# Final scale-and-store pass over batch 1 split into two half-tile pieces per slot, across its loads, scaling and stores

A Trainium2 kernel in raw Bass, reviewed for correctness before it was run.

## The reference

~~~python
import numpy as np
import jax
import jax.numpy as jnp
def _softmax(x, axis=-1):
    return jax.nn.softmax(x, axis=axis)
def _gelu(x):
    return jax.nn.gelu(x, approximate=True)
def _silu(x):
    return jax.nn.silu(x)
def _sigmoid(x):
    return jax.nn.sigmoid(x)
def _layernorm(x, axis=-1, eps=1e-5):
    m = jnp.mean(x, axis=axis, keepdims=True)
    v = jnp.var(x, axis=axis, keepdims=True)
    return (x - m) / jnp.sqrt(v + eps)
def _scatter_add(tgt, idx, src, axis=0):
    return tgt.at[idx].add(src)
def _segment_sum(src, seg, n):
    return jax.ops.segment_sum(src, seg, n)
kernel_name = 'mk_conv_preact_d1_conv_nchw512_e91004'
def setup_inputs(seed: int = 0):
    np.random.seed(seed)
    _w = jnp.asarray
    def _rec_inputs():
        import jax
        import jax.numpy as jnp
        _gk = jax.random.key(seed)
        x = -7.109e-05 + 0.9999 * jax.random.normal(jax.random.fold_in(_gk, 1), (2, 512, 256, 256), jnp.float32)
        return x
    x = _rec_inputs()
    def _L0_conv_setup():
        import jax, jax.numpy as jnp
        import numpy as np
        B, C, H, W = (2, 512, 256, 256)
        EPS = 1e-05
        def _dwconv(x, k):
            return jax.lax.conv_general_dilated(x, k, window_strides=(1, 1), padding='VALID', dimension_numbers=('NCHW', 'OIHW', 'NCHW'), feature_group_count=x.shape[1])
        def _bn_relu(y, gamma, beta):
            m = jnp.mean(y, axis=(0, 2, 3), keepdims=True)
            v = jnp.var(y, axis=(0, 2, 3), keepdims=True)
            yn = (y - m) * jax.lax.rsqrt(v + EPS)
            return jax.nn.relu(yn * gamma.reshape(1, -1, 1, 1) + beta.reshape(1, -1, 1, 1))
        key = jax.random.key(seed)
        ks = jax.random.split(key, 11)
        inp = {'x': jax.random.normal(ks[0], (B, C, H, W), dtype=jnp.float32), 'w1': jax.random.normal(ks[1], (C, 1, H, 1), dtype=jnp.float32) * 0.05, 'w2': jax.random.normal(ks[2], (C, 1, 1, W), dtype=jnp.float32) * 0.05, 'g1': jax.random.uniform(ks[3], (C,), dtype=jnp.float32) + 0.5, 'b1': jax.random.normal(ks[4], (C,), dtype=jnp.float32) * 0.1, 'g2': jax.random.uniform(ks[5], (C,), dtype=jnp.float32) + 0.5, 'b2': jax.random.normal(ks[6], (C,), dtype=jnp.float32) * 0.1, 'lw1': jax.random.normal(ks[7], (2 * C, C), dtype=jnp.float32) * 0.02, 'lb1': jax.random.normal(ks[8], (2 * C,), dtype=jnp.float32) * 0.02, 'lw2': jax.random.normal(ks[9], (C, 2 * C), dtype=jnp.float32) * 0.02, 'lb2': jax.random.normal(ks[10], (C,), dtype=jnp.float32) * 0.02}
        return inp
    _L0_conv_all = _L0_conv_setup()
    _L0_conv_in = {k: v for k, v in _L0_conv_all.items() if k in ('w1', 'w2', 'g1', 'b1', 'g2', 'b2', 'lw1', 'lb1', 'lw2', 'lb2', )}
    del _L0_conv_all
    return {
        "x": x,
        "L0_conv_w1": _L0_conv_in["w1"],
        "L0_conv_w2": _L0_conv_in["w2"],
        "L0_conv_g1": _L0_conv_in["g1"],
        "L0_conv_b1": _L0_conv_in["b1"],
        "L0_conv_g2": _L0_conv_in["g2"],
        "L0_conv_b2": _L0_conv_in["b2"],
        "L0_conv_lw1": _L0_conv_in["lw1"],
        "L0_conv_lb1": _L0_conv_in["lb1"],
        "L0_conv_lw2": _L0_conv_in["lw2"],
        "L0_conv_lb2": _L0_conv_in["lb2"],
    }
def reference(x, L0_conv_w1, L0_conv_w2, L0_conv_g1, L0_conv_b1, L0_conv_g2, L0_conv_b2, L0_conv_lw1, L0_conv_lb1, L0_conv_lw2, L0_conv_lb2):
    import jax
    import jax.numpy as jnp
    def _L0_conv_ref(x, w1, w2, g1, b1, g2, b2, lw1, lb1, lw2, lb2):
        import jax, jax.numpy as jnp
        import numpy as np
        B, C, H, W = (2, 512, 256, 256)
        EPS = 1e-05
        def _dwconv(x, k):
            return jax.lax.conv_general_dilated(x, k, window_strides=(1, 1), padding='VALID', dimension_numbers=('NCHW', 'OIHW', 'NCHW'), feature_group_count=x.shape[1])
        def _bn_relu(y, gamma, beta):
            m = jnp.mean(y, axis=(0, 2, 3), keepdims=True)
            v = jnp.var(y, axis=(0, 2, 3), keepdims=True)
            yn = (y - m) * jax.lax.rsqrt(v + EPS)
            return jax.nn.relu(yn * gamma.reshape(1, -1, 1, 1) + beta.reshape(1, -1, 1, 1))
        b, c, h, w = x.shape
        xl1 = _bn_relu(_dwconv(x, w1), g1, b1)
        xl2 = _bn_relu(_dwconv(x, w2), g2, b2)
        dot_cb = jnp.einsum('bck,bck->cb', xl1[:, :, 0, :], xl2[:, :, :, 0])
        num = dot_cb.reshape(b, c)
        num = num @ lw1.T + lb1
        num = num @ lw2.T + lb2
        num = jax.nn.softmax(num, axis=1)
        return x * num[:, :, None, None]
    def _gn(v, G=32, eps=1e-5):
        B_, C_, H_, W_ = v.shape
        g = v.reshape(B_, G, C_ // G, H_, W_)
        m = jnp.mean(g, axis=(2, 3, 4), keepdims=True)
        s = jnp.var(g, axis=(2, 3, 4), keepdims=True)
        return ((g - m) / jnp.sqrt(s + eps)).reshape(v.shape)
    def _ln_c(v, eps=1e-6):
        m = jnp.mean(v, axis=1, keepdims=True)
        s = jnp.var(v, axis=1, keepdims=True)
        return (v - m) / jnp.sqrt(s + eps)
    def _ln_t(v, eps=1e-5):
        m = jnp.mean(v, axis=-1, keepdims=True)
        s = jnp.var(v, axis=-1, keepdims=True)
        return (v - m) / jnp.sqrt(s + eps)
    def _to_tokens(v):
        B_, C_, H_, W_ = v.shape
        return v.reshape(B_, C_, H_ * W_).transpose(0, 2, 1)
    def _from_tokens(t, like):
        B_, C_, H_, W_ = like.shape
        return t.transpose(0, 2, 1).reshape(B_, C_, H_, W_)
    x = x + _L0_conv_ref(_gn(x), L0_conv_w1, L0_conv_w2, L0_conv_g1, L0_conv_b1, L0_conv_g2, L0_conv_b2, L0_conv_lw1, L0_conv_lb1, L0_conv_lw2, L0_conv_lb2)
    return x
_drawn_inputs = setup_inputs
def setup_inputs(seed=0):
    import zlib
    import numpy as np
    out = dict(_drawn_inputs(seed))
    spreads = {}
    factors = {'L0_conv_w1': 3.719,
     'L0_conv_w2': 181.262,
     'L0_conv_g1': 8.0,
     'L0_conv_b1': 17.115,
     'L0_conv_b2': 8.0,
     'L0_conv_lb1': 200.0,
     'L0_conv_lb2': 200.0,
     'L0_conv_g2': 8.0}
    for name, (base, spread) in spreads.items():
        noise = np.random.default_rng([zlib.crc32(name.encode()), seed]).standard_normal(out[name].shape)
        drawn = base * np.exp(spread * noise) if base else spread * noise
        out[name] = jnp.asarray(drawn.astype(out[name].dtype))
    for name, factor in factors.items():
        out[name] = (out[name] * factor).astype(out[name].dtype)
    return out
~~~

## The kernel before

This version passed the check below.

Parts that the change does not touch are left out, as marked.

~~~python
import concourse.bass as bass
from concourse import mybir
from contextlib import ExitStack
P = 128
B, C, H, W = 2, 512, 256, 256
G = 32
CG = C // G
E = P // CG
JR = H // E
JH = JR // 2
UNITS = 2 * G
S = 9
HALF = JH * W
QG = 4
Q = G // QG
GB = P // CG
HID = 2 * C
HT = HID // P
CT = C // P
GROUP_N = CG * H * W
BN_N = B * W
EPS = 1e-5
POOL_ROWS = 3
DVE_ROWS = JH - POOL_ROWS
SET = 4
SETS = 4
LEFT = 32
FIRST = UNITS // 2
FG = G // 2
FQ = Q // 2
RING3 = 19
KEPT = 4
HELD = 5
REWORK = FIRST - KEPT
AHEAD = 3
REWORK_AT = [u for u in range(FIRST + 1, UNITS - 4) if u not in (FIRST + 9, FIRST + 18)]
LAST_ORDER = list(range(UNITS - HELD, UNITS)) + list(range(UNITS - HELD))
def slot_of(u, b):
    if u < RING3:
        return u % 3 + 4 * b
    if u < FIRST:
        return u % 4 + 4 * b
    if b == 0:
        return u % 4
    return 8 if u == UNITS - 3 else 4 + u % 2 + 2 * (u >= UNITS - 2)
def rework_slot(r):
    return (8, 6, 7)[r % AHEAD]
def last_slot(i):
    return (5, 4, 8, 6, 7, 0, 1, 2, 3)[i % S]
LOADS = [[] for _ in range(S)]
STORES = [[] for _ in range(S)]
for _u in range(FIRST):
    for _b in range(B):
        LOADS[slot_of(_u, _b)].append(("x", _u, _b))
for _u in range(FIRST, UNITS):
    for _b in range(B):
        LOADS[slot_of(_u, _b)].append(("x", _u, _b))
for _r in range(REWORK):
    LOADS[rework_slot(_r)].insert(len(LOADS[rework_slot(_r)]) - 1, ("re", _r))
    STORES[rework_slot(_r)].append(("re", _r))
for _u in range(FIRST - KEPT, UNITS):
    STORES[slot_of(_u, 0)].append(("x", _u, 0))
for _i in range(UNITS):
    if _i >= HELD:
        LOADS[last_slot(_i)].append(("last", _i))
    STORES[last_slot(_i)].append(("last", _i))
def landed(slot, key):
    return 16 * (LOADS[slot].index(key) + 1)
def written(slot, key):
    return 16 * (STORES[slot].index(key) + 1)
def conv_preact(nc, x, w1, w2, g1, b1, g2, b2, w2_rows, lw1, lb1, lw2, lb2, out):
    f32 = mybir.dt.float32
    bf16 = mybir.dt.bfloat16
    ALU = mybir.AluOpType
    ACT = mybir.ActivationFunctionType
    AX = mybir.AxisListType
    x_v = x.rearrange("b (g c) (e j) w -> g (c e) b (j w)", c=CG, e=E)
    out_v = out.rearrange("b (g c) (e j) w -> g (c e) b (j w)", c=CG, e=E)
    with ExitStack() as ctx:
        def sb(name, shape, dt=f32):
            return ctx.enter_context(nc.sbuf_tensor(name, shape, dt))
        def pb(name):
            return ctx.enter_context(nc.psum_tensor(name, [P, 512], f32))
        def sem(name):
            return ctx.enter_context(nc.semaphore(name))
        xs = sb("xs", [P, S, HALF])
        lw1_sb = xs[:, 3].rearrange("p (t o k) -> p t o k", t=CT, o=HT)
        lw2_sb = xs[:, 7].rearrange("p (o c) -> p o c", o=HT)
        taps = sb("taps", [P, 2, JR, 2 * CG])
        w1_sb = sb("w1_sb", [P, G, JR])
        w2_c = sb("w2_c", [P, CT, W])
        w2_copy = sb("w2_copy", [P, 2, W])
        spread = sb("spread", [P, GB, P])
        prod = sb("prod", [P, B, POOL_ROWS, W])
        tree = sb("tree", [P, 2, B, POOL_ROWS, LEFT])
        mul_junk = sb("mul_junk", [P, 2, SET, W], mybir.dt.float8e5)
        sq_junk = sb("sq_junk", [P, HALF], mybir.dt.float8e5)
        mixed = sb("mixed", [P, CT, C])
        z = sb("z", [P, 2, B * W])
# ... lines 100 to 141 left out
        prob_g = sb("prob_g", [P, G])
        scale = sb("scale", [P, B, G])
        shift = sb("shift", [P, B, G])
        ps_w2 = [pb("ps_w2_0"), pb("ps_w2_1")]
        ps_part = [pb("ps_part0"), pb("ps_part1")]
# ... lines 147 to 149 left out
        ps_l = pb("ps_l")
        x_loaded = [sem(f"x_loaded{s}") for s in range(S)]
        x_stored = [sem(f"x_stored{s}") for s in range(S)]
        w1_loaded, w2_loaded, w2c_loaded, small_loaded = (
            sem(n) for n in ("w1_loaded", "w2_loaded", "w2c_loaded", "small_loaded"))
# ... lines 155 to 170 left out
        part_copied = sem("part_copied")
        folded = sem("folded")
        y2_turned = sem("y2_turned")
        lw1_turned, lw1_copied = sem("lw1_turned"), sem("lw1_copied")
        mixed_ready, mixed_copied = sem("mixed_ready"), sem("mixed_copied")
        bias_done, bias_copied = sem("bias_done"), sem("bias_copied")
        moments_ready = sem("moments_ready")
        var_ready, rstd_ready = sem("var_ready"), sem("rstd_ready")
        off_ready, z_done = sem("off_ready"), sem("z_done")
        bn_ready, affine_ready, relu_done = sem("bn_ready"), sem("affine_ready"), sem("relu_done")
        dots_ready, logits_ready = sem("dots_ready"), sem("logits_ready")
        exp_asked, exp_done = sem("exp_asked"), sem("exp_done")
        prob_ready, prob_turned, prob_copied, prob_spread, prob_taken = (
            sem(n) for n in ("prob_ready", "prob_turned", "prob_copied", "prob_spread", "prob_taken"))
        coefs_ready = sem("coefs_ready")
        scaled_first, scaled_kept, reworked, scaled_last = (
            sem(n) for n in ("scaled_first", "scaled_kept", "reworked", "scaled_last"))
        block = ctx.enter_context(nc.Block())
        def bc(ap, n):
            return ap.unsqueeze(len(ap.shape)).to_broadcast(list(ap.shape) + [n])
        def stage(q, n):
            return 16 * q + n
        def batch_of(g):
            return g // QG if g < FG else FQ + g - FG
        def quad_of_batch(k):
            if k < FQ:
                return k
            g = FG + k - FQ
            if g == G - 1:
                return Q - 1
            return g // QG - 1 if g % QG == 0 and g > FG else None
        def part_of(u):
            return slice((u % 2) * HALF, (u % 2 + 1) * HALF)
        @block.sync
        def _(sp):
            def free_of_statistics(u, b):
                sp.wait_ge(rows_done, SETS * (2 * u + b + 1))
                sp.wait_ge(squared, 2 * u + b + 1)
                if u < FIRST:
                    sp.wait_ge(multiplied, 2 * u + b + 1)
                sp.wait_ge(pe_read_x, u + 1)
            def load(u, b):
                s = slot_of(u, b)
                n = LOADS[s].index(("x", u, b))
                if n == 0 and s in (3, 7):
                    sp.wait_ge(mixed_copied, CT)
                    sp.wait_ge(bias_copied, 1)
                elif n:
                    before = LOADS[s][n - 1]
                    if before in STORES[s]:
                        sp.wait_ge(x_stored[s], written(s, before))
                    else:
                        free_of_statistics(before[1], before[2])
                sp.dma_start(xs[:, s, :], x_v[u // 2, :, b, part_of(u)]).then_inc(x_loaded[s], 16)
            def load_again(r):
                s = rework_slot(r)
                if r >= AHEAD:
                    sp.wait_ge(x_stored[s], written(s, ("re", r - AHEAD)))
                elif r:
                    free_of_statistics(FIRST - 3 + r, 1)
                sp.dma_start(xs[:, s, :], x_v[r // 2, :, 0, part_of(r)]).then_inc(x_loaded[s], 16)
            sp.dma_start(w2_c[:], w2_rows.rearrange("(t p) w -> p t w", p=P)).then_inc(w2c_loaded, 16)
            load(0, 0)
            sp.dma_start(w1_sb[:], w1).then_inc(w1_loaded, 16)
            load(0, 1)
            load(1, 0)
            load(1, 1)
            sp.dma_start(w2_sb, w2).then_inc(w2_loaded, 16)
            for i, v in enumerate((g1, b1, g2, b2)):
                sp.dma_start(affine_in[:, i], v.unsqueeze(0).to_broadcast([GB, CG, G])).then_inc(small_loaded, 16)
            sp.dma_start(lb1_sb[:], lb1).then_inc(small_loaded, 16)
            sp.dma_start(bias[:], lb2).then_inc(small_loaded, 16)
            load(2, 0)
            load(2, 1)
            sp.dma_start(lw1_sb.rearrange("p (t b) o k -> p t b (o k)", b=B),
                         lw1.rearrange("(t p b) o -> p t b o", p=P, b=B)).then_inc(lw1_loaded, 16)
            sp.dma_start(lw2_sb, lw2.rearrange("(o p) c -> p o c", p=P)).then_inc(lw2_loaded, 16)
            for u in range(3, FIRST):
                for b in range(B):
                    load(u, b)
            load_again(0)
            load(FIRST, 1)
            load(FIRST + 1, 1)
            load_again(1)
            load_again(2)
            for i in range(0, KEPT, 2):
                u = FIRST - KEPT + i
                sp.wait_ge(scaled_first, i // 2 + 1)
                sp.dma_start(out_v[u // 2, :, 0, part_of(u)], xs[:, slot_of(u, 0), :]
                             ).then_inc(x_stored[slot_of(u, 0)], 16)
            for u in range(FIRST, UNITS):
                load(u, 0)
                if u >= FIRST + 2:
                    load(u, 1)
                if u + 1 in REWORK_AT:
                    load_again(AHEAD + REWORK_AT.index(u + 1))
            for i in range(HELD, UNITS):
                s, u = last_slot(i), LAST_ORDER[i]
                if i < S:
                    sp.wait_ge(x_stored[s], written(s, ("x", UNITS - S + i, 0)))
                else:
                    sp.wait_ge(x_stored[s], written(s, ("last", i - S)))
                sp.dma_start(xs[:, s, :], x_v[u // 2, :, 1, part_of(u)]).then_inc(x_loaded[s], 16)
            for s in range(S):
                sp.wait_ge(x_stored[s], 16 * len(STORES[s]))
        @block.gpsimd
        def _(pool):
            n = [0]
            def then_wait(ins):
                n[0] += 1
                ins.then_inc(pool_step, 1)
                pool.wait_ge(pool_step, n[0])
            def select(t, pattern, base, mult, op, fill):
                return nc.gpsimd.affine_select(out=t, in_=t, compare_op=op, fill=fill, base=base,
                                               pattern=pattern, channel_multiplier=mult)
            then_wait(nc.gpsimd.memset(spread[:], 0.0))
            then_wait(select(spread[:].rearrange("p g (c e) -> p g c e", e=E),
                             [[-CG, GB], [-1, CG], [0, E]], 0, 1, ALU.not_equal, 1.0))
            pool.sem_inc(masks_built, 1)
            then_wait(nc.gpsimd.memset(own[:], 1.0))
            then_wait(select(own[:], [[-E, CG]], 0, 1, ALU.is_ge, 0.0))
            then_wait(select(own[:], [[E, CG]], E - 1, -1, ALU.is_ge, 0.0))
            def build(g):
                qp = g // QG % 2
                if g % QG < 2:
                    nc.gpsimd.tensor_copy(taps[:, g % 2, :, CG * (1 - qp):CG * (2 - qp)],
                                          own[:].unsqueeze(1).to_broadcast([P, JR, CG]))
                nc.gpsimd.tensor_tensor(
                    taps[:, g % 2, :, CG * qp:CG * (qp + 1)], own[:].unsqueeze(1).to_broadcast([P, JR, CG]),
                    bc(w1_sb[:, g, :], CG), ALU.mult).then_inc(taps_ready, 1)
            pool.wait_ge(w1_loaded, 16)
            build(0)
            build(1)
            then_wait(nc.gpsimd.memset(own2[:], 0.0))
            then_wait(nc.gpsimd.tensor_copy(own2[:, 0, 0:CG], own[:]))
            then_wait(nc.gpsimd.tensor_copy(own2[:, 1, CG:2 * CG], own[:]))
# ... lines 307 to 316 left out
            def tree_unit(u):
                g = u // 2
                for b in range(B):
                    s = slot_of(u, b)
                    pool.wait_ge(x_loaded[s], landed(s, ("x", u, b)))
                    if b == 0:
                        pool.wait_ge(w2_copied, g + 1)
                        if u:
                            pool.wait_ge(tree_done, 2 * u)
                    nc.gpsimd.tensor_tensor(
                        prod[:, b], xs[:, s, DVE_ROWS * W:].rearrange("p (r w) -> p r w", w=W),
                        w2_copy[:, g % 2].unsqueeze(1).to_broadcast([P, POOL_ROWS, W]), ALU.mult
                    ).then_inc(multiplied, 1)
                for b in range(B):
                    pool.wait_ge(multiplied, 2 * u + b + 1)
                    nc.gpsimd.tensor_tensor(prod[:, b, :, 0:128], prod[:, b, :, 0:128], prod[:, b, :, 128:256],
                                            ALU.add).then_inc(added, 1)
                for b in range(B):
                    pool.wait_ge(added, 4 * u + b + 1)
                    nc.gpsimd.tensor_tensor(prod[:, b, :, 0:64], prod[:, b, :, 0:64], prod[:, b, :, 64:128],
                                            ALU.add).then_inc(added, 1)
                if u >= 2:
                    pool.wait_ge(y2_done, u - 1)
                for b in range(B):
                    pool.wait_ge(added, 4 * u + 2 + b + 1)
                    nc.gpsimd.tensor_tensor(tree[:, u % 2, b], prod[:, b, :, 0:32], prod[:, b, :, 32:64],
                                            ALU.add).then_inc(tree_done, 1)
            def group_factors(k):
                q = quad_of_batch(k)
                if k < FQ:
                    r, m, width = rstd_a[:, k], nmr_a[:, k], QG * B + B
                else:
                    r, m, width = rstd_b[:, k - FQ], nmr_b[:, k - FQ], (B if q is None else 2 * B)
                pool.wait_ge(var_ready, k + 1)
                def factors(cols):
                    then_wait(nc.gpsimd.tensor_tensor(r[:, cols], var[:, cols], minus_half[:, cols], ALU.pow))
                    return nc.gpsimd.tensor_tensor(m[:, cols], nmean[:, cols], r[:, cols], ALU.mult)
                def offsets():
                    if q:
                        pool.wait_ge(z_done, 4 * q)
                    nc.gpsimd.tensor_tensor(
                        off[:], m[:, width - B:width].unsqueeze(1).to_broadcast([P, 2, B]),
                        bc(tap_sum[:, q % 2, :, q // 2], B), ALU.mult).then_inc(off_ready, 1)
                if k < FQ:
                    then_wait(factors(slice(width - B, width)))
                    offsets()
                    factors(slice(0, width - B)).then_inc(rstd_ready, 1)
                else:
                    factors(slice(0, width)).then_inc(rstd_ready, 1)
                    if q is not None:
                        pool.wait_ge(rstd_ready, k + 1)
                        offsets()
            def channel_factors(q):
                pool.wait_ge(bn_ready, q + 1)
                then_wait(nc.gpsimd.tensor_tensor(bn_var[:], bn_mv[:, :, 1], eps[:], ALU.add))
                then_wait(nc.gpsimd.tensor_tensor(bn_rstd[:], bn_var[:], minus_half[:, 0:2], ALU.pow))
                if q:
                    pool.wait_ge(relu_done, 2 * q)
                then_wait(nc.gpsimd.tensor_tensor(bn_a[:], bn_rstd[:], affine[:, :, 0, q], ALU.mult))
                then_wait(nc.gpsimd.tensor_tensor(bn_m[:], bn_mv[:, :, 0], bn_a[:], ALU.mult))
                nc.gpsimd.tensor_tensor(bn_b[:], affine[:, :, 1, q], bn_m[:], ALU.subtract).then_inc(affine_ready, 1)
            def setup(u):
# ... lines 379 to 416 left out
        def _(pe):
# ... lines 418 to 424 left out
            def convolve(u):
# ... lines 426 to 431 left out
                for b in range(B):
                    pe.wait_ge(x_loaded[s[b]], landed(s[b], ("x", u, b)))
                for j in range(JH):
                    a = j % 4
# ... lines 436 to 588 left out
        def _(act):
            def square(u, b):
                s = slot_of(u, b)
                act.wait_ge(x_loaded[s], landed(s, ("x", u, b)))
                if u or b:
                    act.wait_ge(squared, 2 * u + b)
                nc.scalar.activation(sq_junk[:], xs[:, s, :], ACT.Square,
                                     accum_out=sq_sum[:, u % 2, u // 2, b:b + 1], saturate=False).then_inc(squared, 1)
            def copy_w2(g):
                act.wait_ge(w2_ready, g + 1)
                if g >= 2:
                    act.wait_ge(multiplied, 4 * (g - 1))
                nc.scalar.activation(w2_copy[:, g % 2], ps_w2[g % 2][:, 0:W], ACT.Identity
                                     ).then_inc(w2_copied, 1)
            def copy_parts(g):
                act.wait_ge(pe_read_x, 2 * (g + 1))
                if g >= 2:
                    act.wait_ge(folded, g - 1)
                for b in range(B):
                    nc.scalar.activation(y_part[:, g % 2, b * W:(b + 1) * W], ps_part[g % 2][:, b * W:(b + 1) * W],
                                         ACT.Identity, accum_out=y_sum[:, g, b:b + 1]).then_inc(part_copied, 1)
            def copy_lw1(o):
                act.wait_ge(lw1_turned, o + 1)
                for d in range(2):
                    nc.scalar.activation(
# ... lines 614 to 616 left out
            def copy_mixed(t):
                act.wait_ge(mixed_ready, t + 1)
                nc.scalar.activation(mixed[:, t, :], ps_l[:], ACT.Identity).then_inc(mixed_copied, 1)
            def copy_bias():
                act.wait_ge(bias_done, 1)
                nc.scalar.activation(bias[:], ps_l[0:1, :], ACT.Identity).then_inc(bias_copied, 1)
            def normalise(q):
                r = rstd_a[:, q, QG * B:] if q < FQ else rstd_b[
                    :, (QG * (q + 1) if q < Q - 1 else G - 1) - FG, B:2 * B]
                act.wait_ge(off_ready, q + 1)
                act.wait_ge(folded, QG * (q + 1))
                act.wait_ge(y2_turned, q + 1)
                if q:
                    act.wait_ge(dots_ready, 2 * q)
                if q == FQ:
                    act.wait_ge(prob_turned, 1)
                for i, y in enumerate((ps_y1, ps_y2)):
                    for b in range(B):
                        nc.scalar.activation(z[:, i, b * W:(b + 1) * W], y[:, b * W:(b + 1) * W], ACT.Identity,
                                             scale=r[:, b:b + 1], bias=off[:, i, b:b + 1]).then_inc(z_done, 1)
            def rectify(q):
                act.wait_ge(affine_ready, q + 1)
                for i, to in enumerate((z[:, 0], ps_y2[:])):
                    nc.scalar.activation(to, z[:, i], ACT.Relu, scale=bn_a[:, i:i + 1],
                                         bias=bn_b[:, i:i + 1]).then_inc(relu_done, 1)
            def exponential(row):
                act.wait_ge(exp_asked, row + 1)
                nc.scalar.activation(prob, ps_l[0:1, :], ACT.Exp, bias=neg_max[:], accum_out=exp_sum[:]
                                     ).then_inc(exp_done, 1)
            def scaled_by_act(s, g, done, count):
                nc.scalar.activation(xs[:, s, :], xs[:, s, :], ACT.Identity,
                                     scale=scale[:, 0, g:g + 1], bias=shift[:, 0, g:g + 1]).then_inc(done, 1)
                act.wait_ge(done, count)
            def store(u, b, s):
                act.dma_start(out_v[u // 2, :, b, part_of(u)], xs[:, s, :]).then_inc(x_stored[s], 16)
            def rework(r):
                s = rework_slot(r)
                act.wait_ge(x_loaded[s], landed(s, ("re", r)))
                scaled_by_act(s, r // 2, reworked, r + 1)
                store(r, 0, s)
            def store_first(u):
                act.wait_ge(scaled_first, u - FIRST + 1 + KEPT // 2)
                store(u, 0, slot_of(u, 0))
            copy_w2(0)
            for u in range(FIRST):
# ... lines 662 to 677 left out
                            rectify(q)
            copy_parts(FG - 1)
            normalise(FQ - 1)
            rectify(FQ - 1)
            exponential(0)
            act.wait_ge(coefs_ready, 1)
            for i in range(1, KEPT, 2):
                u = FIRST - KEPT + i
                scaled_by_act(slot_of(u, 0), u // 2, scaled_kept, i // 2 + 1)
                store(u, 0, slot_of(u, 0))
            for r in range(AHEAD):
                rework(r)
            for u in range(FIRST, UNITS):
                for b in range(B):
                    square(u, b)
                    if b == 0 and u % 2 == 0 and u > FIRST:
                        store_first(u - 2)
                        store_first(u - 1)
                    if b == 0 and u in REWORK_AT:
                        rework(AHEAD + REWORK_AT.index(u))
                    if b and u % 2:
                        copy_parts(u // 2)
                    for q in range(FQ, Q - 1):
                        if 2 * u + b == stage(q, 23):
                            normalise(q)
                        if 2 * u + b == stage(q, 27):
                            rectify(q)
            normalise(Q - 1)
            store_first(UNITS - 2)
            rectify(Q - 1)
            store_first(UNITS - 1)
            exponential(1)
            for i, u in enumerate(LAST_ORDER):
                act.wait_ge(scaled_last, i + 1)
                store(u, 1, last_slot(i))
        @block.vector
        def _(dve):
            n = [0]
            def then_wait(ins):
                n[0] += 1
                ins.then_inc(dve_step, 1)
                dve.wait_ge(dve_step, n[0])
            def setup(h):
                if h == 1:
                    dve.wait_ge(w1_loaded, 16)
                    dve.wait_ge(w2_loaded, 16)
                    for i, w in enumerate((w1_sb[:], w2_sb)):
                        last = nc.vector.tensor_reduce(tap_part[:, i], w, AX.X, ALU.add)
                    last.then_inc(taps_summed, 1)
                if h == 3:
                    dve.wait_ge(filter_sums, 1)
                    nc.vector.tensor_copy(tap_sum[:].rearrange("p d i h -> p (d i h)"), ps_m[:, 0:2 * Q]
                                          ).then_inc(filter_copied, 1)
                if h == 6:
                    dve.wait_ge(masks_built, 3)
                    nc.vector.tensor_reduce(same[:], spread[:].rearrange("p l m -> p m l"), AX.X, ALU.add)
                    nc.vector.tensor_reduce(row_mask[:], sum_rows[:].rearrange("p d a c -> p d (a c)"), AX.X, ALU.add)
                    nc.vector.tensor_reduce(
                        affine[:].rearrange("p i k q -> p (i k q)"),
                        affine_in[:].rearrange("p i (q a) -> p (i q) a", a=QG), AX.X, ALU.add
                    ).then_inc(masks_summed, 1)
            sets = [0]
            def multiply_rows(u, b):
                g, s = u // 2, slot_of(u, b)
                dve.wait_ge(x_loaded[s], landed(s, ("x", u, b)))
                if u % 2 == 0 and b == 0:
                    if g < FG:
                        dve.wait_ge(w2_copied, g + 1)
                    else:
                        dve.wait_ge(w2_ready, g + 1)
                    if g % QG == 0 and g >= 2 * QG:
                        dve.wait_ge(y2_turned, g // QG - 1)
                rows = DVE_ROWS if u < FIRST else JH
                for first in range(0, rows, SET):
                    if sets[0] >= 2:
                        dve.wait_ge(rows_done, sets[0] - 1)
                    for j in range(first, min(first + SET, rows)):
                        row = (u % 2) * JH + j
                        last = nc.vector.scalar_tensor_tensor(
                            out=mul_junk[:, sets[0] % 2, j - first, :], in0=xs[:, s, j * W:(j + 1) * W], scalar=1.0, saturate=False,
                            in1=ps_w2[g % 2][:, 0:W], op0=ALU.mult, op1=ALU.mult,
                            accum_out=y2s[:, g % (2 * QG), b, row:row + 1])
                    last.then_inc(rows_done, 1)
                    sets[0] += 1
            def finish_rows(u):
                first = (u % 2) * JH + DVE_ROWS
                dve.wait_ge(tree_done, 2 * (u + 1))
                nc.vector.tensor_reduce(y2s[:, u // 2 % (2 * QG), :, first:first + POOL_ROWS], tree[:, u % 2],
                                        AX.X, ALU.add).then_inc(y2_done, 1)
            def group_moments(k):
                if k < FQ:
                    width = QG * B + B
                else:
                    width = B if quad_of_batch(k) is None else 2 * B
                dve.wait_ge(moments_ready, k + 1)
                if k:
                    dve.wait_ge(rstd_ready, k)
                then_wait(nc.vector.tensor_scalar(nmean[:, 0:width], ps_m[:, 0:width], -1.0, None, ALU.mult))
                then_wait(nc.vector.scalar_tensor_tensor(
                    out=var[:, 0:width], in0=ps_m[:, 0:width], scalar=1.0, in1=nmean[:, 0:width],
                    op0=ALU.mult, op1=ALU.mult))
                then_wait(nc.vector.tensor_tensor(ps_m[:, 64:64 + width], ps_m[:, width:2 * width], var[:, 0:width],
                                                  ALU.add))
                nc.vector.tensor_scalar(var[:, 0:width], ps_m[:, 64:64 + width], 0.0, EPS, ALU.max, ALU.add
                                        ).then_inc(var_ready, 1)
            def channel_moments(q):
                if q:
                    dve.wait_ge(affine_ready, q)
                for i in range(2):
                    dve.wait_ge(z_done, 4 * q + 2 * (i + 1))
                    last = nc.vector.bn_stats(bn_st[:, i], z[:, i])
                then_wait(last)
                for i in range(2):
                    last = nc.vector.bn_aggr(bn_mv[:, i], bn_st[:, i])
                last.then_inc(bn_ready, 1)
            def dot_products(q):
                dve.wait_ge(relu_done, 2 * (q + 1))
                for b in range(B):
                    nc.vector.scalar_tensor_tensor(
# ... lines 797 to 799 left out
            def softmax(row):
                dve.wait_ge(logits_ready, row + 1)
                nc.vector.reduce_max(neg_max[:], ps_l[0:1, :], AX.X, negate=True).then_inc(exp_asked, 1)
                dve.wait_ge(exp_done, row + 1)
                nc.vector.reciprocal(exp_sum[:], exp_sum[:]).then_inc(prob_ready, 1)
                dve.wait_ge(prob_turned, row + 1)
                nc.vector.tensor_tensor(prob_m[:], ps_y1[:, 0:CT].unsqueeze(1).to_broadcast([P, GB, CT]),
                                        bc(block_mask[:], CT), ALU.mult).then_inc(prob_copied, 1)
                dve.wait_ge(prob_spread, row + 1)
            p_of_group = ps_m[:, 0:G].rearrange("p (l t) -> p t l", t=CT)
            def coefficients_first_half(row):
                p_a = p_of_group[:, 0:CT // 2].rearrange("p t (q a) -> p t q a", a=QG)
                views = [t[:, row, 0:FG].rearrange("p (t q a) -> p t q a", t=CT // 2, a=QG) for t in (scale, shift)]
                facts = [t[:, :, row:QG * B:B].rearrange("p (t q) a -> p t q a", t=CT // 2) for t in (rstd_a, nmr_a)]
                for t in range(CT // 2):
                    nc.vector.tensor_tensor(views[0][:, t], facts[0][:, t], p_a[:, t], ALU.mult)
                    last = nc.vector.tensor_tensor(views[1][:, t], facts[1][:, t], p_a[:, t], ALU.mult)
                return last
            def coefficients_second_half(row):
                views = [t[:, row, FG:].rearrange("p (t l) -> p t l", l=GB) for t in (scale, shift)]
                facts = [t[:, :, row].rearrange("p (t l) -> p t l", l=GB) for t in (rstd_b, nmr_b)]
                nc.vector.tensor_tensor(views[0], facts[0], p_of_group[:, CT // 2:], ALU.mult)
                return nc.vector.tensor_tensor(views[1], facts[1], p_of_group[:, CT // 2:], ALU.mult)
            def scaled_by_dve(s, b, g):
                return nc.vector.tensor_scalar(xs[:, s, :], xs[:, s, :], scale[:, b, g:g + 1], shift[:, b, g:g + 1],
                                               ALU.mult, ALU.add)
            def coefficients_of_group(g):
                dve.wait_ge(rstd_ready, batch_of(g) + 1)
                k = g - FG
                nc.vector.tensor_scalar(scale[:, 0, g:g + 1], rstd_b[:, k, 0:1], prob_g[:, g:g + 1], 1.0,
                                        ALU.mult, ALU.add)
                then_wait(nc.vector.tensor_scalar(shift[:, 0, g:g + 1], nmr_b[:, k, 0:1], prob_g[:, g:g + 1], None,
                                                  ALU.mult))
            def scale_first(u):
                scaled_by_dve(slot_of(u, 0), 0, u // 2).then_inc(scaled_first, 1)
            for u in range(FIRST):
                for b in range(B):
# ... lines 837 to 852 left out
            then_wait(coefficients_first_half(0))
            nc.vector.tensor_scalar(scale[:, 0, 0:FG], scale[:, 0, 0:FG], 1.0, None, ALU.add).then_inc(coefs_ready, 1)
            nc.vector.tensor_copy(prob_g[:].rearrange("p (t l) -> p t l", l=GB), p_of_group).then_inc(prob_taken, 1)
            dve.wait_ge(coefs_ready, 1)
            for i in range(0, KEPT, 2):
                scale_first(FIRST - KEPT + i)
            dve.wait_ge(prob_taken, 1)
            for u in range(FIRST, UNITS):
                for b in range(B):
                    multiply_rows(u, b)
                    if b and u % 2 and u < UNITS - 1:
                        g = u // 2
                        group_moments(batch_of(g))
                        coefficients_of_group(g)
                        scale_first(u - 1)
                        scale_first(u)
                    for q in range(FQ, Q - 1):
                        if 2 * u + b == stage(q, 24):
                            channel_moments(q)
                        if 2 * u + b == stage(q, 28):
                            dot_products(q)
            group_moments(batch_of(G - 1))
            coefficients_of_group(G - 1)
            scale_first(UNITS - 2)
            channel_moments(Q - 1)
            scale_first(UNITS - 1)
            dot_products(Q - 1)
            softmax(1)
            coefficients_first_half(1)
            then_wait(coefficients_second_half(1))
            then_wait(nc.vector.tensor_scalar(scale[:, 1], scale[:, 1], 1.0, None, ALU.add))
            for i, u in enumerate(LAST_ORDER):
                s = last_slot(i)
                if i >= HELD:
                    dve.wait_ge(x_loaded[s], landed(s, ("last", i)))
                scaled_by_dve(s, 1, u // 2).then_inc(scaled_last, 1)
def kernel(**inputs):
    import numpy as np
    import concourse.bacc as bacc
    from concourse.bass_utils import run_bass_kernel_spmd
    a = {k.replace("L0_conv_", ""): np.asarray(v) for k, v in inputs.items()}
    def by_partition(w):
        return w.reshape(G, CG, E, -1).transpose(1, 2, 0, 3).reshape(P, G, -1)
    laid = {
        "x": a["x"],
        "w1": by_partition(a["w1"].reshape(C, H)),
        "w2": by_partition(a["w2"].reshape(C, W)),
        **{n: a[n].reshape(G, CG).T for n in ("g1", "b1", "g2", "b2")},
        "w2_rows": a["w2"].reshape(C, W),
        "lw1": a["lw1"].T, "lb1": a["lb1"].reshape(HT, P).T,
        "lw2": a["lw2"].T, "lb2": a["lb2"].reshape(1, C),
    }
    nc = bacc.Bacc("TRN2", target_bir_lowering=False, num_devices=1)
    arrays, args = {}, []
    for name, v in laid.items():
        arrays[f"in_{name}"] = np.ascontiguousarray(v)
        args.append(nc.dram_tensor(f"in_{name}", v.shape, mybir.dt.from_np(v.dtype), kind="ExternalInput").ap())
    out = nc.dram_tensor("out_0", (B, C, H, W), mybir.dt.float32, kind="ExternalOutput").ap()
    conv_preact(nc, *args, out)
    r = run_bass_kernel_spmd(nc, [arrays], core_ids=[0])
    return r.results[0]["out_0"]
~~~

## The change

The last pass multiplies and shifts every batch-1 half-tile and writes it out, moving each 4096-column tile as at most one load, one vector instruction and one store. This version cuts each tile into `CUTS = 2` pieces of 2048 columns. The store of the first piece can then start while the second is still being scaled, and the next load into a slot can start when only its half has been stored. The load and store ledgers get one entry per piece, so the semaphore thresholds still come from `landed` and `written`.

~~~diff
--- before.py
+++ after.py
@@ -32,8 +32,10 @@
 KEPT = 4
 HELD = 5
 REWORK = FIRST - KEPT
 AHEAD = 3
+CUTS = 2
+CUT = HALF // CUTS
 REWORK_AT = [u for u in range(FIRST + 1, UNITS - 4) if u not in (FIRST + 9, FIRST + 18)]
 LAST_ORDER = list(range(UNITS - HELD, UNITS)) + list(range(UNITS - HELD))
 def slot_of(u, b):
     if u < RING3:
@@ -60,11 +62,12 @@
     STORES[rework_slot(_r)].append(("re", _r))
 for _u in range(FIRST - KEPT, UNITS):
     STORES[slot_of(_u, 0)].append(("x", _u, 0))
 for _i in range(UNITS):
-    if _i >= HELD:
-        LOADS[last_slot(_i)].append(("last", _i))
-    STORES[last_slot(_i)].append(("last", _i))
+    for _c in range(CUTS):
+        if _i >= HELD:
+            LOADS[last_slot(_i)].append(("last", _i, _c))
+        STORES[last_slot(_i)].append(("last", _i, _c))
 def landed(slot, key):
     return 16 * (LOADS[slot].index(key) + 1)
 def written(slot, key):
     return 16 * (STORES[slot].index(key) + 1)
@@ -200,8 +203,10 @@
                 return Q - 1
             return g // QG - 1 if g % QG == 0 and g > FG else None
         def part_of(u):
             return slice((u % 2) * HALF, (u % 2 + 1) * HALF)
+        def cut(u, c):
+            return slice((u % 2) * HALF + c * CUT, (u % 2) * HALF + (c + 1) * CUT)
         @block.sync
         def _(sp):
             def free_of_statistics(u, b):
                 sp.wait_ge(rows_done, SETS * (2 * u + b + 1))
@@ -265,13 +270,14 @@
                 if u + 1 in REWORK_AT:
                     load_again(AHEAD + REWORK_AT.index(u + 1))
             for i in range(HELD, UNITS):
                 s, u = last_slot(i), LAST_ORDER[i]
-                if i < S:
-                    sp.wait_ge(x_stored[s], written(s, ("x", UNITS - S + i, 0)))
-                else:
-                    sp.wait_ge(x_stored[s], written(s, ("last", i - S)))
-                sp.dma_start(xs[:, s, :], x_v[u // 2, :, 1, part_of(u)]).then_inc(x_loaded[s], 16)
+                for c in range(CUTS):
+                    if i < S:
+                        sp.wait_ge(x_stored[s], written(s, ("x", UNITS - S + i, 0)))
+                    else:
+                        sp.wait_ge(x_stored[s], written(s, ("last", i - S, c)))
+                    sp.dma_start(xs[:, s, cut(0, c)], x_v[u // 2, :, 1, cut(u, c)]).then_inc(x_loaded[s], 16)
             for s in range(S):
                 sp.wait_ge(x_stored[s], 16 * len(STORES[s]))
         @block.gpsimd
         def _(pool):
@@ -707,10 +713,12 @@
             rectify(Q - 1)
             store_first(UNITS - 1)
             exponential(1)
             for i, u in enumerate(LAST_ORDER):
-                act.wait_ge(scaled_last, i + 1)
-                store(u, 1, last_slot(i))
+                s = last_slot(i)
+                for c in range(CUTS):
+                    act.wait_ge(scaled_last, CUTS * i + c + 1)
+                    act.dma_start(out_v[u // 2, :, 1, cut(u, c)], xs[:, s, cut(0, c)]).then_inc(x_stored[s], 16)
         @block.vector
         def _(dve):
             n = [0]
             def then_wait(ins):
@@ -882,11 +890,14 @@
             then_wait(coefficients_second_half(1))
             then_wait(nc.vector.tensor_scalar(scale[:, 1], scale[:, 1], 1.0, None, ALU.add))
             for i, u in enumerate(LAST_ORDER):
                 s = last_slot(i)
-                if i >= HELD:
-                    dve.wait_ge(x_loaded[s], landed(s, ("last", i)))
-                scaled_by_dve(s, 1, u // 2).then_inc(scaled_last, 1)
+                g = u // 2
+                for c in range(CUTS):
+                    if i >= HELD:
+                        dve.wait_ge(x_loaded[s], landed(s, ("last", i, c)))
+                    nc.vector.tensor_scalar(xs[:, s, cut(0, c)], xs[:, s, cut(0, c)], scale[:, 1, g:g + 1],
+                                            shift[:, 1, g:g + 1], ALU.mult, ALU.add).then_inc(scaled_last, 1)
 def kernel(**inputs):
     import numpy as np
     import concourse.bacc as bacc
     from concourse.bass_utils import run_bass_kernel_spmd
~~~

## The check

The check is the build for the chip, then a run in the instruction-level simulator with its race detector on. The run must end, and the outputs must be finite and agree with the reference within bounds. The ways it can end:

A. it passes
B. a data race: two accesses to the same memory (SBUF, PSUM or DRAM) that nothing orders, a PSUM bank conflict among them
C. a semaphore race: a wait that different increments can meet, or an increment or clear that is not ordered with a wait and can change what the wait sees
D. deadlock or hang: instructions wait on each other for ever, whether the build finds the cycle, the simulator stops, or the run times out
E. NaN or inf turns up in an output or on the way
F. wrong values: finite, but they differ from the reference by more than the check allows
G. a read of memory that was never written or still holds another tile's data, or an access out of bounds
H. the build refuses the kernel: no space, an operand or instruction that the hardware rules do not allow, or a check of the builder such as low-precision accumulation
I. the chip stops the program with an error

## The review, before the run

Only the last pass changes. The risk lies in its three semaphore families, `x_loaded[s]`, `x_stored[s]` and `scaled_last`.

**Shapes and indices.** `HALF` is 16 × 256 = 4096, so `CUT` is 2048. `cut(0, c)` gives columns 0–2047 and 2048–4095 of the slot. `cut(u, c)` adds `(u % 2) * HALF` on the DRAM side. The pieces tile the old range exactly, and each DMA moves 128 partitions of 8 KiB. Safe.

**`scaled_last`.** DVE increments it 64 × 2 = 128 times in program order. ACT waits for `CUTS * i + c + 1`, which runs from 1 to 128. One in-order engine makes every increment, so each threshold names one instruction. Safe.

**Ledger counts.** The module loop appends pieces in the order in which the engines issue them. The tail wait `16 * len(STORES[s])` covers both pieces. Earlier entries keep their positions, because the `last` entries are appended after all others. Safe.

**Overlap of bytes.** The two pieces of a slot are disjoint. DVE scales piece c in place, ACT stores piece c, and SP refills piece c. If every threshold meant what its ledger says, no bytes would conflict.

**`x_loaded[s]`.** Before, a slot's next load waited until the previous tile had been consumed or stored, so at most one load was in flight per semaphore. Now SP issues two loads that both do `.then_inc(x_loaded[s], 16)`. No wait for the first to land stands between them.

Take i = 5, slot 0. `LOADS[0]` holds 7 + 3 + 8 = 18 `x` entries, so the semaphore stands at 288. Both pieces wait for the same value, `written(0, ("x", 60, 0))` = 16 × 9 = 144, so they are issued back to back. DVE then waits for `landed(0, ("last", 5, 0))` = 304 before it reads columns 0–2047. The second load raises the same semaphore towards 320. Eight increments from each load can bring the count to 304 while piece 0 is incomplete. The Trainium skill's page "DMA: Bandwidth & Descriptors" describes this case: a DMA's increments come from separate engines, completion is not in issue order, and two in-flight DMAs need separate semaphores. Issuing both from SP therefore does not order their completions.

**`x_stored[s]`.** The same fault appears on the other side. ACT issues the two stores of a slot after `scaled_last` values one apart, with no wait for the first store to finish. Slot 5 has no earlier stores, so `("last", 0, 0)` is 16 and `("last", 0, 1)` is 32. SP waits for 16 before it loads i = 9, piece 0, over columns 0–2047. The second store's increments can meet that wait while the first store is still reading those columns. Only the second wait, for 32, is sound, because it needs every increment.

**Why the old code was sound.** It had at most one load and one store per visit to a slot, each drained before the next on that semaphore. `small_loaded` does take several DMAs, but its waits are not shown; a wait for the full total would be sound.

**Other risks.** Nothing new can block. Every threshold is reachable, and a piece's wait depends only on DMAs issued earlier in the chain. The arithmetic is unchanged: the same `tensor_scalar` on fewer columns, with `scale[:, 1]` settled by the `then_wait` calls before the loop. SBUF use does not grow. PSUM is not touched.

The least trusted place is the pair of loads per slot on one `x_loaded[s]`, with the wait for the first piece's count. The pair of stores on `x_stored[s]` comes next. A detector that assumed in-order completion within a queue would let both through. One that takes the waits at their word reports an ambiguous wait, or failing that, unordered accesses to the slot.

Chances: A 15%, B 7%, C 74%, D 1%, E 0.5%, F 1%, G 0.5%, H 0.5%, I 0.5%.

Forecast: C.

## The result

The version failed with a semaphore race.

~~~text
SemaphoreRace: DVE (I-7954) waits for semaphore $100 x_loaded0 >= 304, which can be met by SP (I-609) (incremented it to 304) and also by SP (I-611) (incremented it to 320): on hardware the wait may pass after either.
~~~

## The repair

A later version passed the same check. Against the failing version:

~~~diff
--- before.py
+++ after.py
@@ -30,18 +30,19 @@
 FQ = Q // 2
 RING3 = 19
 KEPT = 4
 HELD = 5
 REWORK = FIRST - KEPT
 AHEAD = 3
 CUTS = 2
 CUT = HALF // CUTS
 REWORK_AT = [u for u in range(FIRST + 1, UNITS - 4) if u not in (FIRST + 9, FIRST + 18)]
+HELD_IN = (5, 4, 8, 6, 7)
 LAST_ORDER = list(range(UNITS - HELD, UNITS)) + list(range(UNITS - HELD))
 def slot_of(u, b):
     if u < RING3:
         return u % 3 + 4 * b
     if u < FIRST:
         return u % 4 + 4 * b
     if b == 0:
         return u % 4
     return 8 if u == UNITS - 3 else 4 + u % 2 + 2 * (u >= UNITS - 2)
@@ -56,23 +57,18 @@
         LOADS[slot_of(_u, _b)].append(("x", _u, _b))
 for _u in range(FIRST, UNITS):
     for _b in range(B):
         LOADS[slot_of(_u, _b)].append(("x", _u, _b))
 for _r in range(REWORK):
     LOADS[rework_slot(_r)].insert(len(LOADS[rework_slot(_r)]) - 1, ("re", _r))
     STORES[rework_slot(_r)].append(("re", _r))
 for _u in range(FIRST - KEPT, UNITS):
     STORES[slot_of(_u, 0)].append(("x", _u, 0))
-for _i in range(UNITS):
-    for _c in range(CUTS):
-        if _i >= HELD:
-            LOADS[last_slot(_i)].append(("last", _i, _c))
-        STORES[last_slot(_i)].append(("last", _i, _c))
 def landed(slot, key):
     return 16 * (LOADS[slot].index(key) + 1)
 def written(slot, key):
     return 16 * (STORES[slot].index(key) + 1)
 def conv_preact(nc, x, w1, w2, g1, b1, g2, b2, w2_rows, lw1, lb1, lw2, lb2, out):
     f32 = mybir.dt.float32
     bf16 = mybir.dt.bfloat16
     ALU = mybir.AluOpType
     ACT = mybir.ActivationFunctionType
@@ -147,18 +143,20 @@
         shift = sb("shift", [P, B, G])
         ps_w2 = [pb("ps_w2_0"), pb("ps_w2_1")]
         ps_part = [pb("ps_part0"), pb("ps_part1")]
         ps_y1 = pb("ps_y1")
         ps_y2 = pb("ps_y2")
         ps_m = pb("ps_m")
         ps_l = pb("ps_l")
         x_loaded = [sem(f"x_loaded{s}") for s in range(S)]
         x_stored = [sem(f"x_stored{s}") for s in range(S)]
+        last_loaded = [[sem(f"last_loaded{s}_{c}") for c in range(CUTS)] for s in range(S)]
+        last_stored = [[sem(f"last_stored{s}_{c}") for c in range(CUTS)] for s in range(S)]
         w1_loaded, w2_loaded, w2c_loaded, small_loaded = (
             sem(n) for n in ("w1_loaded", "w2_loaded", "w2c_loaded", "small_loaded"))
         lw1_loaded, lw2_loaded = sem("lw1_loaded"), sem("lw2_loaded")
         pool_step, dve_step = sem("pool_step"), sem("dve_step")
         masks_built = sem("masks_built")
         masks_summed = sem("masks_summed")
         taps_ready = sem("taps_ready")
         taps_summed = sem("taps_summed")
         filter_sums, filter_copied = sem("filter_sums"), sem("filter_copied")
@@ -269,22 +267,25 @@
                     load(u, 1)
                 if u + 1 in REWORK_AT:
                     load_again(AHEAD + REWORK_AT.index(u + 1))
             for i in range(HELD, UNITS):
                 s, u = last_slot(i), LAST_ORDER[i]
                 for c in range(CUTS):
                     if i < S:
                         sp.wait_ge(x_stored[s], written(s, ("x", UNITS - S + i, 0)))
                     else:
-                        sp.wait_ge(x_stored[s], written(s, ("last", i - S, c)))
-                    sp.dma_start(xs[:, s, cut(0, c)], x_v[u // 2, :, 1, cut(u, c)]).then_inc(x_loaded[s], 16)
+                        sp.wait_ge(last_stored[s][c], 16 * (i // S))
+                    sp.dma_start(xs[:, s, cut(0, c)], x_v[u // 2, :, 1, cut(u, c)]).then_inc(last_loaded[s][c], 16)
             for s in range(S):
                 sp.wait_ge(x_stored[s], 16 * len(STORES[s]))
+                items = [i for i in range(UNITS) if last_slot(i) == s]
+                for c in range(CUTS):
+                    sp.wait_ge(last_stored[s][c], 16 * len(items))
         @block.gpsimd
         def _(pool):
             n = [0]
             def then_wait(ins):
                 n[0] += 1
                 ins.then_inc(pool_step, 1)
                 pool.wait_ge(pool_step, n[0])
             def select(t, pattern, base, mult, op, fill):
                 return nc.gpsimd.affine_select(out=t, in_=t, compare_op=op, fill=fill, base=base,
@@ -711,19 +712,19 @@
             normalise(Q - 1)
             store_first(UNITS - 2)
             rectify(Q - 1)
             store_first(UNITS - 1)
             exponential(1)
             for i, u in enumerate(LAST_ORDER):
                 s = last_slot(i)
                 for c in range(CUTS):
                     act.wait_ge(scaled_last, CUTS * i + c + 1)
-                    act.dma_start(out_v[u // 2, :, 1, cut(u, c)], xs[:, s, cut(0, c)]).then_inc(x_stored[s], 16)
+                    act.dma_start(out_v[u // 2, :, 1, cut(u, c)], xs[:, s, cut(0, c)]).then_inc(last_stored[s][c], 16)
         @block.vector
         def _(dve):
             n = [0]
             def then_wait(ins):
                 n[0] += 1
                 ins.then_inc(dve_step, 1)
                 dve.wait_ge(dve_step, n[0])
             def setup(h):
                 if h == 1:
@@ -888,19 +889,19 @@
             softmax(1)
             coefficients_first_half(1)
             then_wait(coefficients_second_half(1))
             then_wait(nc.vector.tensor_scalar(scale[:, 1], scale[:, 1], 1.0, None, ALU.add))
             for i, u in enumerate(LAST_ORDER):
                 s = last_slot(i)
                 g = u // 2
                 for c in range(CUTS):
                     if i >= HELD:
-                        dve.wait_ge(x_loaded[s], landed(s, ("last", i, c)))
+                        dve.wait_ge(last_loaded[s][c], 16 * (i // S if last_slot(i) in HELD_IN else i // S + 1))
                     nc.vector.tensor_scalar(xs[:, s, cut(0, c)], xs[:, s, cut(0, c)], scale[:, 1, g:g + 1],
                                             shift[:, 1, g:g + 1], ALU.mult, ALU.add).then_inc(scaled_last, 1)
 def kernel(**inputs):
     import numpy as np
     import concourse.bacc as bacc
     from concourse.bass_utils import run_bass_kernel_spmd
     a = {k.replace("L0_conv_", ""): np.asarray(v) for k, v in inputs.items()}
     def by_partition(w):
         return w.reshape(G, CG, E, -1).transpose(1, 2, 0, 3).reshape(P, G, -1)
~~~

## Which parts matter

Each of these was run through the same check:

- only the part of the repair at lines 65 to 69 (from `for _i in range(UNITS):`) of the failing version: was refused by the build ("ValueError: ('last', 0, 0) is not in list /   line 917, in kernel: conv_preact(nc, *args, out) /   line 204, in conv_preact: @block.sync")
- the repair without its part at lines 65 to 69 (from `for _i in range(UNITS):`) of the failing version: deadlocked ("DeadlockException: Deadlock detected! / simulate(): machine quiescent with 5 timeline(s) still parked — deadlock: /   core 0 I-8213: parked on SemWait { wait: SyncWait { sync_type: semaphore, id: 97, ant_name: Some("barrier_Pool_Activation_PE_DVE_SP_release"), wait_mode: sem_ge_imm, wait_value: Some(1), wait_reg: None }, receive_overhead_ns: 4 }")
- the repair without its part at lines 278 to 282 (from `sp.wait_ge(x_stored[s], written(s, ("last", i - S, c)))`) of the failing version: was refused by the build ("ValueError: ('last', 0, 0) is not in list /   line 920, in kernel: conv_preact(nc, *args, out) /   line 207, in conv_preact: @block.sync")
- the repair without its part at lines 720 to 720 (from `act.dma_start(out_v[u // 2, :, 1, cut(u, c)], xs[:, s, cut(0, c)]).the`) of the failing version: deadlocked ("DeadlockException: Deadlock detected! / simulate(): machine quiescent with 17 timeline(s) still parked — deadlock: /   core 0 I-4738: parked on SemWait { wait: SyncWait { sync_type: semaphore, id: 207, ant_name: Some("scaled_last"), wait_mode: sem_ge_imm, wait_value: Some(19), wait_reg: None }, receive_overhead_ns: 4 }")
- the repair without its part at lines 897 to 897 (from `dve.wait_ge(x_loaded[s], landed(s, ("last", i, c)))`) of the failing version: was refused by the build ("ValueError: ('last', 5, 0) is not in list /   line 923, in kernel: conv_preact(nc, *args, out) /   line 722, in conv_preact: @block.vector")
- only the part of the repair at lines 39 to 39 (from `LAST_ORDER = list(range(UNITS - HELD, UNITS)) + list(range(UNITS - HEL`) of the failing version: failed with a semaphore race, as before

## Why

The fault is that two DMAs in flight share one counting semaphore, while a wait asks for the first one's share of the count. These lines make it:

- The ledger loop appends `("last", _i, _c)` for each `_c`, so each piece gets its own step of 16 on one semaphore.
- SP issues both loads of a visit with `.then_inc(x_loaded[s], 16)`.
- DVE waits `dve.wait_ge(x_loaded[s], landed(s, ("last", i, c)))` before scaling piece c.

The arithmetic gives the message. Slot 0 has 7 + 3 + 8 = 18 earlier loads, so `x_loaded[0]` stands at 288. At i = 5, `last_slot(5)` is 0, and the two pieces take it to 304 and 320. Both loads wait for the same `x_stored[0]` value, 144, so nothing between them waits for the first to land. The message names those totals: a wait for 304, SP I-609 raising to 304 and SP I-611 raising to 320. The second load's increments can meet a wait meant for the first.

The stores have the same shape. ACT issues both pieces' stores with `.then_inc(x_stored[s], 16)`, and SP waits `written(s, ("last", i - S, c))` before refilling piece c. No message shown names `x_stored`, so whether the checker would report it on its own is not run.

The repair gives each slot and piece its own `last_loaded[s][c]` and `last_stored[s][c]`. SP loads piece c of visit i only after `last_stored[s][c]` shows the previous visit's store of that piece complete. That store followed DVE's scaling, which followed the previous load of the piece. The next store follows the new load in turn. At most one DMA is therefore in flight on each of these new semaphores, and each wait on them has one possible cause. This cures the race and does not merely silence the check.

The new counts agree. Slots in `HELD_IN` get their first last-pass load at i = 9 to 13, where `i // S` is 1. The others get theirs at i = 5 to 8, where `i // S + 1` is 1.

The partial runs show that the pieces belong together:

- Line 39 alone still raced. `HELD_IN` only feeds the new DVE count.
- Removing the ledger loop alone was refused by the build, because `('last', 0, 0)` was still looked up. Keeping the old SP wait or the old DVE wait was refused in the same way.
- Keeping the ledger loop deadlocked. In code order, ACT's last-pass stores now raise only `last_stored`, and SP's tail wait is `sp.wait_ge(x_stored[s], 16 * len(STORES[s]))`. By the code, SP waits for ledger entries that no store pays for. The quoted line, a barrier release, fits this but does not name that wait.
- Keeping the old store increment at line 720 deadlocked. In code order, at i = 9 SP waits `last_stored[5][0] >= 16` before its load, DVE waits for that load before scaling, and ACT waits `scaled_last >= 19` before storing. 19 is 2 × 9 + 0 + 1, the wait in the quoted line. ACT's store at i = 0 paid `x_stored[5]` instead, so SP never passes.

The split into pieces put the second DMA in flight, but the split, the `cut` slices and `scaled_last` are not wrong in themselves: the repair keeps them and passes. No run repairs only the load side or only the store side in a form that builds and ends. So the evidence does not settle whether the load side alone would satisfy the check.

## On a chip

It can do harm on a chip. The Trainium skill's page "DMA: Bandwidth & Descriptors" says completion is not in issue order, and reports stale data read on trn2 when two DMAs in flight shared one semaphore. By the code, DVE could then scale columns that have not landed, and a refill could overwrite columns still being stored; no chip run of this kernel is shown.

## The review in hindsight

The forecast was right, and the review named the very wait that the tool reports. The deciding step was counting slot 0's ledger to 288, placing the two pieces at 304 and 320, and seeing that both loads wait for the same 144.

There is a real flaw. On the stores the review says "Only the second wait, for 32, is sound, because it needs every increment." That assumes no third store on `x_stored[5]` can be issued before SP passes that wait.

The code allows one. At i = 9, SP loads piece 0 after the wait for 16 and then waits for 32 before piece 1. Once piece 0 has landed and been scaled, ACT may store it. Nothing makes that wait for the store of piece 1 from i = 0. Its increments, which take the count towards 48, can meet the wait for 32.

The loads repeat this. The load at i = 14, piece 0, needs no store on slot 0 later than that of i = 5, piece 0, so it can be in flight together with the load of i = 5, piece 1. Hence, with refills issued piece by piece, a wait for the sum of both pieces is not safe either; the repair gives each piece its own semaphore. No run shows these later waits being reported.

## What to carry to other kernels

When a transfer is split into pieces, list for each completion semaphore every DMA that can be in flight at once. If there are two, a wait for a partial count does not say which one finished, even when one engine issued both in order. Give each piece in flight its own semaphore, and check that its next DMA is issued only after the previous one has been waited for. Move the increments, all waits, the ledgers and the tail drain together, since the partial moves tried here were refused, deadlocked or still raced.
